# A change to a kernel

A Trainium2 kernel in Tile for eight cores. Each change is traced through the code before it is run; then its result is given, and at the end why.

## The inputs

From the reference program:

~~~python
kernel_name = 'mk_flamingo_gated_d1_seqx_r4_a30753'
~~~

The reference program's inputs, by name, type and shape, before any split over the cores:

~~~text
x: bfloat16 [32, 256, 256]
ctx_1024: bfloat16 [32, 256, 256]
g_xattn: bfloat16 [1]
g_ffn: bfloat16 [1]
L0_xattn_Wq: bfloat16 [256, 1024]
L0_xattn_Wkv: bfloat16 [256, 2048]
L0_xattn_Wout: bfloat16 [1024, 256]
L0_xattn_bout: bfloat16 [256]
L0_ffn_ln1_g: bfloat16 [256]
L0_ffn_ln1_b: bfloat16 [256]
L0_ffn_w1: bfloat16 [1024, 256]
L0_ffn_b1: bfloat16 [1024]
L0_ffn_ln2_g: bfloat16 [1024]
L0_ffn_ln2_b: bfloat16 [1024]
L0_ffn_w2: bfloat16 [256, 1024]
L0_ffn_b2: bfloat16 [256]
~~~

## The kernel

This version passes the check below. Lines that stand in the diff are not repeated here, as marked.

~~~python
import ml_dtypes
import numpy as np
from concourse import mybir
F32 = mybir.dt.float32
BF16 = mybir.dt.bfloat16
FP16 = mybir.dt.float16
AF = mybir.ActivationFunctionType
OP = mybir.AluOpType
AX = mybir.AxisListType
ET = mybir.EngineType
P = 128
D = 256
H = 1024
NT = 8
G = 2
NG = NT // G
MAGIC = 1536.0
LN_EPS = 1e-5
FLOOR = 1e-5
# ... lines 20 to 25 stand in the diff
    ident_bf = nc.inline_tensor(np.eye(P, dtype=ml_dtypes.bfloat16), name="ident_bf")
    ident_hf = nc.inline_tensor(np.eye(P, dtype=np.float16), name="ident_hf")
    x_v = ins["x"][:, :, :].rearrange("b s d -> (b s) d").rearrange("(p j) d -> p j d", p=P)
    c_v = ins["ctx_1024"][:, :, :].rearrange("b s d -> (b s) d").rearrange("(p j) d -> p j d", p=P)
    out_v = (
        out[:, :, :]
        .rearrange("b s d -> (b s) d")
        .rearrange("(r p j) d -> p r (j d)", r=8, p=P)
# ... lines 34 to 42 stand in the diff
        tc.psum_pool(name="psQ", bufs=1) as psQ,
        tc.psum_pool(name="psO", bufs=1) as psO,
    ):
        idb = const.tile([P, P], BF16, name="idb")
        idh = const.tile([P, P], FP16, name="idh")
        wv = const.tile([P, 2, H], BF16, name="wv")
        wo = const.tile([P, 8, D], BF16, name="wo")
        w1 = const.tile([P, 8 * D], BF16, name="w1")
        w2 = const.tile([P, 2 * H], BF16, name="w2")
        xs = [const.tile([P, G * D], BF16, name=f"xs{g}") for g in range(NG)]
# ... lines 53 to 59 stand in the diff
        g1b = const.tile([P, G * D], BF16, name="g1b")
        l1b = const.tile([P, G * D], BF16, name="l1b")
        g2b = const.tile([P, H], BF16, name="g2b")
        l2b = const.tile([P, H], BF16, name="l2b")
        gates = const.tile([P, 2], BF16, name="gates")
        def bcast(k):
# ... lines 66 to 301 stand in the diff
~~~

## The check

Each version is built for the chip and then run in the instruction-level simulator with its race detector on. The run must end, and the outputs must be finite and agree with the reference within bounds. A version can fail by a data race, a semaphore race, a deadlock, NaN or inf, wrong values, a read of memory that it has not written, or a refusal by the build. The simulator fills memory that was never written with NaN and refuses most reads of bytes that still belong to an earlier tile. Tile gives a tile its slot at its first write; tiles of one tag take their slots in the order in which the code first writes them, while other ready work may be reordered; a deadlock over slots is found when the kernel is built.

## Change 1, to the kernel above

~~~diff
--- before.py
+++ after.py
@@ -20,6 +20,65 @@
 def input_shard_spec():
     cores = ("core_a", "core_b", "hbm")
     return {"x": (cores, None, None), "ctx_1024": (cores, None, None)}
+R = dict(
+    gx=3.0, gf=6.0, bo=6.0, b2=10.0, wv0=3.9, wv1=4.6, wo=6.2, w1=8.4, idh=8.0, w2=13.5, b1=12.0, g1=11.0, g2=14.5, l2=15.5,
+    cs0=6.6, xs0=8.9, cs1=10.0, xs1=10.5, cs2=14.5, xs2=15.0, cs3=15.5, xs3=16.0,
+)
+class Graph:
+    def __init__(self):
+        self.ops = []
+        self.by = {}
+    def op(self, name, eng, cost, deps, fn, alloc=None, free=None, ready=0.0, due=None):
+        o = dict(name=name, eng=eng, cost=cost, deps=list(deps), fn=fn, alloc=alloc, free=free, ready=ready, due=due)
+        assert name not in self.by
+        self.ops.append(o)
+        self.by[name] = o
+    def order(self, slots, lat=0.17):
+        succ = {o["name"]: [] for o in self.ops}
+        for o in self.ops:
+            for d in o["deps"]:
+                succ[d].append(o)
+        late = {}
+        def latest(o):
+            if o["name"] not in late:
+                ends = [latest(s) - lat for s in succ[o["name"]]]
+                if o["due"] is not None:
+                    ends.append(o["due"])
+                late[o["name"]] = min(ends, default=1e6) - o["cost"]
+            return late[o["name"]]
+        for o in self.ops:
+            latest(o)
+        clock = {}
+        done = {}
+        have = {k: [0.0] * n for k, n in slots.items()}
+        left = list(self.ops)
+        seq = []
+        while left:
+            best = None
+            for o in left:
+                if any(d not in done for d in o["deps"]):
+                    continue
+                if o["alloc"] and not have[o["alloc"]]:
+                    continue
+                t = max([o["ready"], clock.get(o["eng"], 0.0)] + [done[d] + lat for d in o["deps"]])
+                if o["alloc"]:
+                    t = max(t, min(have[o["alloc"]]) + lat)
+                key = (t, late[o["name"]])
+                if best is None or key < best[0]:
+                    best = (key, o, t)
+            start = best[2]
+            o = best[1]
+            if o["alloc"]:
+                have[o["alloc"]].remove(min(have[o["alloc"]]))
+            end = start + o["cost"]
+            clock[o["eng"]] = end
+            done[o["name"]] = end
+            if o["free"]:
+                have[o["free"]].append(end)
+            left.remove(o)
+            seq.append((start, o))
+        seq.sort(key=lambda p: p[0])
+        return seq
 def kernel(tc, ins, outs):
     nc = tc.nc
     out = outs[0]
@@ -34,9 +93,9 @@
     )
     with (
         tc.sbuf_pool(name="const", bufs=1) as const,
-        tc.sbuf_pool(name="work", bufs=3) as work,
+        tc.sbuf_pool(name="work", bufs=4) as work,
         tc.sbuf_pool(name="xst", bufs=4) as xst,
-        tc.sbuf_pool(name="small", bufs=6) as small,
+        tc.sbuf_pool(name="small", bufs=8) as small,
         tc.psum_pool(name="psU", bufs=2) as psU,
         tc.psum_pool(name="psY", bufs=1) as psY,
         tc.psum_pool(name="psX", bufs=1) as psX,
@@ -53,7 +112,7 @@
         cs = [const.tile([P, G * D], BF16, name=f"cs{g}") for g in range(NG)]
         b1row = const.tile([1, H], BF16, name="b1row")
         borow = const.tile([1, D], BF16, name="borow")
-        bog = const.tile([1, G * D], BF16, name="bog")
+        bog = const.tile([1, D], BF16, name="bog")
         ones1 = const.tile([1, P], BF16, name="ones1")
         onesf = const.tile([P, P], F32, name="onesf")
         b2b = const.tile([P, D], BF16, name="b2b")
@@ -66,236 +125,315 @@
             return ins[k][:].partition_broadcast(P)
         def half(v, g):
             return v[:, g * G : (g + 1) * G, :].rearrange("p j d -> p (j d)")
+        zero = const.tile([P, 512], BF16, name="zero")
+        nc.vector.memset(zero[:], 0.0)
         nc.scalar.preload_act_table(AF.Gelu)
-        nc.sync.dma_start(idb[:], ident_bf[:])
+        wv_v = ins["L0_xattn_Wkv"][:, H : 2 * H].rearrange("(k p) f -> p k f", p=P)
+        wo_v = ins["L0_xattn_Wout"][:, :].rearrange("(k p) f -> p k f", p=P)
+        nc.sync.dma_start(wv[:, :, 0:512], wv_v[:, :, 0:512])
+        nc.scalar.dma_start(idb[:], ident_bf[:])
+        nc.sync.dma_start(wv[:, :, 512:H], wv_v[:, :, 512:H])
         nc.scalar.dma_start(gates[:, 0:1], bcast("g_xattn"))
-        nc.sync.dma_start(wv[:], ins["L0_xattn_Wkv"][:, H : 2 * H].rearrange("(k p) f -> p k f", p=P))
-        nc.scalar.dma_start(wo[:], ins["L0_xattn_Wout"][:, :].rearrange("(k p) f -> p k f", p=P))
+        nc.sync.dma_start(wo[:, 0:4, :], wo_v[:, 0:4, :])
+        nc.scalar.dma_start(wo[:, 4:8, :], wo_v[:, 4:8, :])
         nc.sync.dma_start(cs[0][:], half(c_v, 0))
+        nc.scalar.dma_start(w1[:].rearrange("p (k f) -> p k f", k=8), ins["L0_ffn_w1"][:, :].rearrange("(k p) f -> p k f", p=P))
+        nc.gpsimd.dma_start(borow[:], ins["L0_xattn_bout"][:].partition_broadcast(1))
         nc.sync.dma_start(xs[0][:], half(x_v, 0))
-        nc.gpsimd.dma_start(borow[:], ins["L0_xattn_bout"][:].partition_broadcast(1))
         nc.gpsimd.dma_start(idh[:], ident_hf[:])
-        nc.sync.dma_start(w1[:].rearrange("p (k f) -> p k f", k=8), ins["L0_ffn_w1"][:, :].rearrange("(k p) f -> p k f", p=P))
         for i in range(G):
             nc.gpsimd.dma_start(g1b[:, i * D : (i + 1) * D], bcast("L0_ffn_ln1_g"))
             nc.gpsimd.dma_start(l1b[:, i * D : (i + 1) * D], bcast("L0_ffn_ln1_b"))
-        nc.gpsimd.dma_start(b1row[:], ins["L0_ffn_b1"][:].partition_broadcast(1))
         nc.sync.dma_start(cs[1][:], half(c_v, 1))
         nc.sync.dma_start(xs[1][:], half(x_v, 1))
         nc.gpsimd.dma_start(gates[:, 1:2], bcast("g_ffn"))
         nc.gpsimd.dma_start(b2b[:], bcast("L0_ffn_b2"))
+        nc.gpsimd.dma_start(b1row[:], ins["L0_ffn_b1"][:].partition_broadcast(1))
+        nc.sync.dma_start(w2[:].rearrange("p (k f) -> p k f", k=2), ins["L0_ffn_w2"][:, :].rearrange("(k p) f -> p k f", p=P))
         nc.gpsimd.dma_start(g2b[:], bcast("L0_ffn_ln2_g"))
         nc.gpsimd.dma_start(l2b[:], bcast("L0_ffn_ln2_b"))
-        nc.sync.dma_start(w2[:].rearrange("p (k f) -> p k f", k=2), ins["L0_ffn_w2"][:, :].rearrange("(k p) f -> p k f", p=P))
         for g in range(2, NG):
             nc.sync.dma_start(cs[g][:], half(c_v, g))
             nc.sync.dma_start(xs[g][:], half(x_v, g))
         nc.vector.memset(ones1[:], 1.0)
         nc.vector.memset(onesf[:], 1.0)
+        onesb = const.tile([P, P], BF16, name="onesb")
+        nc.vector.memset(onesb[:], 1.0)
         mhalf = const.tile([P, G], F32, name="mhalf")
         nc.vector.memset(mhalf[:], -0.5)
+        epst = const.tile([P, 1], F32, name="epst")
+        nc.vector.memset(epst[:], LN_EPS)
         tgx = const.tile([P, 1], F32, name="tgx")
-        nc.scalar.activation(tgx[:], gates[:, 0:1], AF.Tanh)
+        tgf = const.tile([P, 1], F32, name="tgf")
+        b2g = const.tile([P, G * D], F32, name="b2g")
         wvT = const.tile([P, 8, D], BF16, name="wvT")
+        M = const.tile([P, 2, D], BF16, name="M")
+        w1T = const.tile([P, 2, H], BF16, name="w1T")
+        w2T = const.tile([P, 8, D], BF16, name="w2T")
+        sc2 = const.tile([P, 1], F32, name="sc2")
+        gr = Graph()
+        op = gr.op
+        V, A, G_, T_ = nc.vector, nc.scalar, nc.gpsimd, nc.tensor
+        st8 = {}
+        def sm(name, w=1):
+            return const.tile([P, w], F32, name=name)
+        def warm():
+            pw = psU.tile([P, 512], F32, tag="U")
+            for _ in range(9):
+                nc.tensor.matmul(pw[:], zero[:, 0:P], zero[:], start=True, stop=True)
+        op("warm", "PE", 3.9, [], warm, alloc="U", free="U")
+        op("tgx", "ACT", 0.1, [], lambda: A.activation(tgx[:], gates[:, 0:1], AF.Tanh), ready=R["gx"])
+        op("tgf", "ACT", 0.1, [], lambda: A.activation(tgf[:], gates[:, 1:2], AF.Tanh), ready=R["gf"])
+        op("bog", "ACT", 0.25, ["tgx"], lambda: A.activation(bog[:], borow[:], AF.Copy, scale=tgx[0:1, :]), ready=R["bo"])
+        for i in range(G):
+            op(f"b2g{i}", "POOL", 0.45, ["tgf"], lambda i=i: G_.tensor_scalar(b2g[:, i * D : (i + 1) * D], b2b[:], tgf[:], 1.0, OP.mult, OP.mult), ready=R["b2"])
         for h in range(2):
-            pt = (psX if h == 0 else psQ).tile([P, 4, D], BF16, tag="T")
-            for i in range(4):
-                for c in range(2):
-                    n = h * 4 + i
-                    nc.tensor.transpose(pt[:, i, c * P : (c + 1) * P], wv[:, c, n * P : (n + 1) * P], idb[:])
-            nc.vector.tensor_copy(wvT[:, h * 4 : h * 4 + 4, :], pt[:])
-        M = const.tile([P, 2, D], BF16, name="M")
-        for c in range(2):
-            pm = psO.tile([P, D], F32, tag="O")
-            for n in range(8):
-                nc.tensor.matmul(pm[:], wvT[:, n, c * P : (c + 1) * P], wo[:, n, :], start=(n == 0), stop=(n == 7))
-            nc.scalar.activation(M[:, c, :], pm[:], AF.Copy, scale=tgx[:])
-        for i in range(G):
-            nc.scalar.activation(bog[:, i * D : (i + 1) * D], borow[:], AF.Copy, scale=tgx[0:1, :])
-        def absmean(w, name):
-            scr = work.tile([P, 2048], BF16, tag="wscr")
-            tot = const.tile([P, 1], F32, name=name + "tot")
-            nc.scalar.activation(scr[:], w[:], AF.Abs, accum_out=tot[:])
-            ps = psO.tile([P, 1], F32, tag="O")
-            nc.tensor.matmul(ps[:], onesf[:], tot[:], start=True, stop=True)
-            mean = const.tile([P, 1], F32, name=name + "mean")
-            nc.vector.tensor_scalar(mean[:], ps[:], 1.0 / (D * H), FLOOR, OP.mult, OP.max)
-            inv = const.tile([P, 1], F32, name=name + "inv")
-            nc.vector.reciprocal(inv[:], mean[:])
-            return mean, inv
-        def ternary(eng, w, inv, name):
-            q = const.tile([P, 2048], FP16, name=name + "q")
-            eng.tensor_scalar(q[:], w[:], inv[:], MAGIC, OP.mult, OP.add)
-            q2 = const.tile([P, 2048], FP16, name=name + "q2")
-            eng.tensor_scalar(q2[:], q[:], MAGIC + 1.0, MAGIC - 1.0, OP.min, OP.max)
-            return q2
-        xT = {}
-        xbs = {}
-        us = {}
-        def xstage(g):
-            pct = psX.tile([P, G, 2, P], BF16, tag="T")
-            for i in range(G):
-                for c in range(2):
-                    nc.tensor.transpose(pct[:, i, c, :], cs[g][:, i * D + c * P : i * D + (c + 1) * P], idb[:])
-            ctT = xst.tile([P, G, 2, P], BF16, tag="ctT")
-            nc.scalar.copy(ctT[:], pct[:])
-            py = psY.tile([P, G * D], F32, tag="Y")
-            for i in range(G):
-                sl = slice(i * D, (i + 1) * D)
-                nc.tensor.matmul(py[:, sl], idb[:], xs[g][:, sl], start=True, stop=False)
-                nc.tensor.matmul(py[:, sl], ones1[:], bog[:, sl], start=False, stop=False)
-                for c in range(2):
-                    nc.tensor.matmul(py[:, sl], ctT[:, i, c, :], M[:, c, :], start=False, stop=(c == 1))
-            st = small.tile([P, G, 6], F32, tag="st")
-            mv = small.tile([P, G, 2], F32, tag="mv")
-            for i in range(G):
-                nc.vector.bn_stats(st[:, i, :], py[:, i * D : (i + 1) * D])
-            for i in range(G):
-                nc.vector.bn_aggr(mv[:, i, :], st[:, i, :])
-            vv = small.tile([P, G], F32, tag="vv")
-            nc.vector.tensor_scalar(vv[:], mv[:, :, 1], 1.0 + LN_EPS, LN_EPS * LN_EPS, OP.mult, OP.add)
-            rr = small.tile([P, G], F32, tag="rr")
-            nc.gpsimd.tensor_tensor(rr[:], vv[:], mhalf[:], OP.pow)
-            xb = xst.tile([P, G * D], F32, tag="xb")
-            nc.vector.tensor_tensor(xb[:], py[:], b2g[:], OP.add)
-            nmr = small.tile([P, G], F32, tag="nmr")
-            nc.vector.scalar_tensor_tensor(nmr[:], mv[:, :, 0], -1.0, rr[:], OP.mult, OP.mult)
-            z = xst.tile([P, G * D], BF16, tag="z")
-            for i in range(G):
-                sl = slice(i * D, (i + 1) * D)
-                nc.scalar.activation(z[:, sl], py[:, sl], AF.Identity, bias=nmr[:, i : i + 1], scale=rr[:, i : i + 1])
-            z2 = xst.tile([P, G * D], BF16, tag="z2")
-            h1 = xst.tile([P, G, D], BF16, tag="h1")
-            nc.vector.tensor_tensor(z2[:], z[:], g1b[:], OP.mult)
-            nc.vector.tensor_tensor(h1[:].rearrange("p a b -> p (a b)"), z2[:], l1b[:], OP.add)
-            am = small.tile([P, G], F32, tag="am")
-            nc.vector.tensor_reduce(am[:], h1[:], AX.X, OP.max, apply_absolute_value=True)
-            amc = small.tile([P, G], F32, tag="amc")
-            nc.vector.tensor_scalar(amc[:], am[:], FLOOR, 1.0 / 127.0, OP.max, OP.mult)
-            s1 = small.tile([P, G], F32, tag="s1")
-            nc.vector.reciprocal(s1[:], amc[:])
-            stp = small.tile([P, G], F32, tag="stp")
-            nc.vector.tensor_scalar(stp[:], amc[:], mw1[:], None, OP.mult)
-            q1 = xst.tile([P, G, D], FP16, tag="q1")
-            hd = xst.tile([P, G, D], BF16, tag="hd")
-            for i in range(G):
-                nc.gpsimd.tensor_scalar(q1[:, i, :], h1[:, i, :], s1[:, i : i + 1], MAGIC, OP.mult, OP.add)
-                nc.gpsimd.tensor_scalar(hd[:, i, :], q1[:, i, :], -MAGIC, stp[:, i : i + 1], OP.add, OP.mult)
-            pht = psX.tile([P, G, 2, P], BF16, tag="T")
-            for i in range(G):
-                for c in range(2):
-                    nc.tensor.transpose(pht[:, i, c, :], hd[:, i, c * P : (c + 1) * P], idb[:])
-            hT = xst.tile([P, G, 2, P], BF16, tag="hT")
-            nc.scalar.copy(hT[:], pht[:])
-            xT[g] = hT
-            xbs[g] = xb
-        def main_a(j):
-            g, i = divmod(j, G)
-            hT = xT[g]
-            pu = psU.tile([P, H], F32, tag="U")
-            for f in range(2):
-                sl = slice(f * 512, (f + 1) * 512)
-                nc.tensor.matmul(pu[:, sl], ones1[:], b1row[:, sl], start=True, stop=False)
-                for c in range(2):
-                    nc.tensor.matmul(pu[:, sl], hT[:, i, c, :], w1T[:, c, sl], start=False, stop=(c == 1))
-            u = work.tile([P, H], BF16, tag="u")
-            su = small.tile([P, 2], F32, tag="su")
-            nc.scalar.activation(u[:], pu[:], AF.Gelu, accum_out=su[:, 0:1])
-            scr = work.tile([P, H], BF16, tag="scr")
-            nc.scalar.activation(scr[:], u[:], AF.Square, scale=1.0 / 32.0, accum_out=su[:, 1:2])
-            nm2 = small.tile([P, 1], F32, tag="nm2")
-            nc.vector.scalar_tensor_tensor(nm2[:], su[:, 0:1], -1.0 / (H * H), su[:, 0:1], OP.mult, OP.mult)
-            var = small.tile([P, 1], F32, tag="var")
-            nc.vector.tensor_scalar(var[:], nm2[:], su[:, 1:2], 0.0, OP.add, OP.max)
-            vae = small.tile([P, 1], F32, tag="vae")
-            nc.vector.tensor_scalar(vae[:], var[:], LN_EPS, None, OP.add)
-            r2 = small.tile([P, 1], F32, tag="r2")
-            nc.gpsimd.tensor_tensor(r2[:], vae[:], mhalf[:, 0:1], OP.pow)
-            me = small.tile([P, 1], F32, tag="me")
-            nc.vector.tensor_scalar(me[:], su[:, 0:1], 1.0 / H, None, OP.mult)
-            t = work.tile([P, H], BF16, tag="t")
-            nc.vector.tensor_scalar(t[:], u[:], me[:], r2[:], OP.subtract, OP.mult)
-            a = work.tile([P, H], BF16, tag="a")
-            nc.gpsimd.tensor_tensor(a[:], t[:], g2b[:], OP.mult)
-            c2 = work.tile([P, H], BF16, tag="c2")
-            nc.vector.tensor_tensor(c2[:], a[:], l2b[:], OP.add)
-            am2 = small.tile([P, 1], F32, tag="am2")
-            nc.vector.tensor_reduce(am2[:], c2[:], AX.X, OP.max, apply_absolute_value=True)
-            ac2 = small.tile([P, 1], F32, tag="ac2")
-            nc.vector.tensor_scalar(ac2[:], am2[:], FLOOR, 1.0 / 127.0, OP.max, OP.mult)
-            s2 = small.tile([P, 1], F32, tag="s2")
-            nc.vector.reciprocal(s2[:], ac2[:])
-            dq = small.tile([P, 1], F32, tag="dq")
-            nc.gpsimd.tensor_scalar(dq[:], ac2[:], sc2[:], 1.0, OP.mult, OP.mult)
-            q2 = work.tile([P, H], FP16, tag="q2")
-            nc.vector.tensor_scalar(q2[:], c2[:], s2[:], MAGIC, OP.mult, OP.add)
-            us[j] = (q2, dq)
-        def main_b(j):
-            g, i = divmod(j, G)
-            q2, dq = us.pop(j)
-            pq = psQ.tile([P, H], FP16, tag="T")
-            for n in range(8):
-                nc.tensor.transpose(pq[:, n * P : (n + 1) * P], q2[:, n * P : (n + 1) * P], idh[:])
-            qT = work.tile([P, H], BF16, tag="qT")
-            nc.scalar.activation(qT[:], pq[:], AF.Copy, bias=-MAGIC)
-            po = psO.tile([P, D], F32, tag="O")
-            for n in range(8):
-                nc.tensor.matmul(po[:], qT[:, n * P : (n + 1) * P], w2T[:, n, :], start=(n == 0), stop=(n == 7))
-            nc.vector.scalar_tensor_tensor(mine[j][:], po[:], dq[:], xbs[g][:, i * D : (i + 1) * D], OP.mult, OP.add)
-        mine = [const.tile([P, D], BF16, name=f"mine{j}") for j in range(NT)]
-        every = [const.tile([P, 8, D], BF16, name=f"every{j}") for j in range(NT)]
-        with tc.collective(
-            replica_groups=[list(range(8))], shared_outs=[e[:] for e in every], sems=NT
-        ) as cc:
-            mw1, inv1 = absmean(w1, "w1")
-            w1q = ternary(nc.vector, w1, inv1, "w1")
-            w1T = const.tile([P, 2, H], BF16, name="w1T")
-            for c in range(2):
-                pt = psQ.tile([P, H], FP16, tag="T")
-                for n in range(8):
-                    nc.tensor.transpose(pt[:, n * P : (n + 1) * P], w1q[:, n * D + c * P : n * D + (c + 1) * P], idh[:])
-                nc.vector.tensor_scalar(w1T[:, c, :], pt[:], -MAGIC, None, OP.add)
-            tgf = const.tile([P, 1], F32, name="tgf")
-            nc.scalar.activation(tgf[:], gates[:, 1:2], AF.Tanh)
-            b2g = const.tile([P, G * D], F32, name="b2g")
-            for i in range(G):
-                nc.gpsimd.tensor_scalar(b2g[:, i * D : (i + 1) * D], b2b[:], tgf[:], 1.0, OP.mult, OP.mult)
-            xstage(0)
-            xstage(1)
-            mw2, inv2 = absmean(w2, "w2")
-            w2q = ternary(nc.gpsimd, w2, inv2, "w2")
-            w2T = const.tile([P, 8, D], BF16, name="w2T")
-            for h in range(2):
-                pt = psQ.tile([P, 4, D], FP16, tag="T")
+            def wv_t(h=h):
+                pt = st8["wvp", h] = psU.tile([P, 4, D], BF16, tag="U", name="pt")
                 for i in range(4):
                     for c in range(2):
                         n = h * 4 + i
-                        nc.tensor.transpose(pt[:, i, c * P : (c + 1) * P], w2q[:, c * H + n * P : c * H + (n + 1) * P], idh[:])
-                nc.scalar.activation(w2T[:, h * 4 : h * 4 + 4, :], pt[:], AF.Copy, bias=-MAGIC)
-            sc2 = const.tile([P, 1], F32, name="sc2")
-            nc.vector.tensor_scalar(sc2[:], mw2[:], tgf[:], None, OP.mult)
-            main_a(0)
-            main_a(1)
-            xstage(2)
-            main_a(2)
-            main_b(0)
-            main_a(3)
-            main_b(1)
-            xstage(3)
-            main_a(4)
-            main_b(2)
-            main_a(5)
-            main_b(3)
-            main_a(6)
-            main_b(4)
-            main_a(7)
-            main_b(5)
-            main_b(6)
-            main_b(7)
+                        T_.transpose(pt[:, i, c * P : (c + 1) * P], wv[:, c, n * P : (n + 1) * P], idb[:])
+            def wv_e(h=h):
+                if h == 0:
+                    V.tensor_copy(wvT[:, 0:4, :], st8["wvp", h][:])
+                else:
+                    A.copy(wvT[:, 4:8, :], st8["wvp", h][:])
+            op(f"wvt{h}", "PE", 0.6, ["warm"], wv_t, alloc="U", ready=R[f"wv{h}"])
+            op(f"wve{h}", "DVE" if h == 0 else "ACT", 0.6 if h == 0 else 0.92, [f"wvt{h}"], wv_e, free="U")
+        for h in range(2):
+            for c in range(2):
+                def pm(h=h, c=c):
+                    if h == 0:
+                        st8["pm", c] = (psO if c == 0 else psY).tile([P, D], F32, tag="O" if c == 0 else "Y", name="pm")
+                    for n in range(h * 4, h * 4 + 4):
+                        T_.matmul(st8["pm", c][:], wvT[:, n, c * P : (c + 1) * P], wo[:, n, :], start=(n == 0), stop=(n == 7))
+                op(f"pm{h}{c}", "PE", 0.5, [f"wve{h}"] + ([f"pm0{c}"] if h else []), pm, alloc=("O" if c == 0 else "Y") if h == 0 else None, ready=R["wo"])
+        for c in range(2):
+            def mev(c=c):
+                if c == 0:
+                    A.activation(M[:, c, :], st8["pm", c][:], AF.Copy, scale=tgx[:])
+                else:
+                    V.tensor_scalar(M[:, c, :], st8["pm", c][:], tgx[:], None, OP.mult)
+            op(f"M{c}", "ACT" if c == 0 else "DVE", 0.4, [f"pm1{c}", "tgx"], mev, free="O" if c == 0 else "Y")
+        def weight(w, src, rdy, dstT):
+            tot = sm(w + "tot", 2)
+            mean = sm(w + "mean")
+            inv = sm(w + "inv")
+            q = const.tile([P, 2048], FP16, name=w + "q")
+            q2 = const.tile([P, 2048], FP16, name=w + "q2")
+            if w == "w1":
+                def aa():
+                    scr = work.tile([P, H], BF16, tag="scr", name="scr")
+                    A.activation(scr[:], src[:, 0:H], AF.Abs, accum_out=tot[:, 0:1])
+                op(w + "a0", "ACT", 1.04, [], aa, ready=rdy)
+                op(w + "a1", "DVE", 1.14, [], lambda: V.tensor_reduce(tot[:, 1:2], src[:, H:], AX.X, OP.add, apply_absolute_value=True), ready=rdy)
+                def msum():
+                    ps = st8[w + "ps"] = psO.tile([P, 1], F32, tag="O", name="ps")
+                    T_.matmul(ps[:], onesf[:], tot[:, 0:1], start=True, stop=False)
+                    T_.matmul(ps[:], onesf[:], tot[:, 1:2], start=False, stop=True)
+                op(w + "s", "PE", 0.7, [w + "a0", w + "a1"], msum, alloc="O")
+                op(w + "mean", "DVE", 0.07, [w + "s"], lambda: V.tensor_scalar(mean[:], st8[w + "ps"][:], 1.0 / (D * H), FLOOR, OP.mult, OP.max), free="O")
+            else:
+                ab = const.tile([P, 2048], BF16, name=w + "ab")
+                def a0():
+                    V.tensor_scalar(ab[:].bitcast(mybir.dt.uint16), src[:].bitcast(mybir.dt.uint16), 0x7FFF, None, OP.bitwise_and)
+                def msum():
+                    ps = st8[w + "ps"] = psQ.tile([P, 512], F32, tag="T", name="ps")
+                    for k in range(4):
+                        T_.matmul(ps[:], onesb[:], ab[:, k * 512 : (k + 1) * 512], start=(k == 0), stop=(k == 3))
+                op(w + "a", "DVE", 0.62, [], a0, ready=rdy)
+                op(w + "s", "PE", 0.9, [w + "a"], msum, alloc="Q")
+                op(w + "r", "DVE", 0.65, [w + "s"], lambda: V.tensor_reduce(tot[:, 0:1], st8[w + "ps"][:], AX.X, OP.add), free="Q")
+                op(w + "mean", "DVE", 0.07, [w + "r"], lambda: V.tensor_scalar(mean[:], tot[:, 0:1], 1.0 / (D * H), FLOOR, OP.mult, OP.max))
+            op(w + "inv", "DVE", 0.07, [w + "mean"], lambda: V.reciprocal(inv[:], mean[:]))
+            for f in range(2):
+                sl = slice(f * H, (f + 1) * H)
+                on_pool = w == "w2"
+                op(f"{w}q{f}", "POOL" if on_pool else "DVE", 0.95 if on_pool else 0.4, [w + "inv"],
+                   lambda sl=sl, e=(G_ if on_pool else V): e.tensor_scalar(q[:, sl], src[:, sl], inv[:], MAGIC, OP.mult, OP.add))
+                op(f"{w}c{f}", "DVE", 0.34, [f"{w}q{f}"], lambda sl=sl: V.tensor_scalar(q2[:, sl], q[:, sl], MAGIC + 1.0, MAGIC - 1.0, OP.min, OP.max))
+            return mean, q2
+        mw1, w1q = weight("w1", w1, R["w1"], w1T)
+        for f in range(2):
+            def w1t(f=f):
+                if f == 0:
+                    st8["w1p"] = psU.tile([P, 2, H], FP16, tag="U", name="w1p")
+                for n in range(f * 4, f * 4 + 4):
+                    for c in range(2):
+                        T_.transpose(st8["w1p"][:, c, n * P : (n + 1) * P], w1q[:, n * D + c * P : n * D + (c + 1) * P], idh[:])
+            op(f"w1t{f}", "PE", 0.6, [f"w1c{f}"] + (["w1t0"] if f else []), w1t, alloc="U" if f == 0 else None, ready=R["idh"])
+        op("w1e0", "DVE", 0.6, ["w1t1"], lambda: V.tensor_scalar(w1T[:, 0, :], st8["w1p"][:, 0, :], -MAGIC, None, OP.add))
+        op("w1e1", "ACT", 0.92, ["w1t1", "w1e0"], lambda: A.activation(w1T[:, 1, :], st8["w1p"][:, 1, :], AF.Copy, bias=-MAGIC), free="U")
+        gr.by["w1e1"]["deps"].remove("w1e0")
+        mw2, w2q = weight("w2", w2, R["w2"], w2T)
+        op("sc2", "DVE", 0.13, ["w2mean", "tgf"], lambda: V.tensor_scalar(sc2[:], mw2[:], tgf[:], None, OP.mult))
+        for h in range(2):
+            def w2t(h=h):
+                pt = st8["w2p", h] = psQ.tile([P, 4, D], FP16, tag="T", name="w2p")
+                for i in range(4):
+                    for c in range(2):
+                        n = h * 4 + i
+                        T_.transpose(pt[:, i, c * P : (c + 1) * P], w2q[:, c * H + n * P : c * H + (n + 1) * P], idh[:])
+            def w2e(h=h):
+                V.tensor_scalar(w2T[:, 4 * h : 4 * h + 4, :], st8["w2p", h][:], -MAGIC, None, OP.add)
+            op(f"w2t{h}", "PE", 0.6, ["w2c0", "w2c1"], w2t, alloc="Q")
+            op(f"w2e{h}", "DVE", 0.6, [f"w2t{h}"], w2e, free="Q")
+        for g in range(NG):
+            def tiles(g=g):
+                d = {}
+                for nm, dt in (("ctT", BF16), ("z", BF16), ("z2", BF16), ("h1", BF16), ("q1", FP16), ("hd", BF16), ("hT", BF16)):
+                    d[nm] = const.tile([P, G * D], dt, name=f"{nm}{g}")
+                d["xb"] = const.tile([P, G * D], F32, name=f"xb{g}")
+                d["st"] = const.tile([P, G, 6], F32, name=f"st{g}")
+                d["mv"] = const.tile([P, G, 2], F32, name=f"mv{g}")
+                for nm in ("vv", "rr", "nmr", "am", "amc", "s1", "stp"):
+                    d[nm] = sm(f"{nm}{g}", G)
+                return d
+            d = st8["x", g] = tiles()
+            def ctp(g=g, d=d):
+                p = d["pct"] = psX.tile([P, G * D], BF16, tag="T", name="pct")
+                for k in range(2 * G):
+                    T_.transpose(p[:, k * P : (k + 1) * P], cs[g][:, k * P : (k + 1) * P], idb[:])
+            def py(g=g, d=d):
+                p = d["py"] = psY.tile([P, G * D], F32, tag="Y", name="py")
+                for i in range(G):
+                    sl = slice(i * D, (i + 1) * D)
+                    T_.matmul(p[:, sl], idb[:], xs[g][:, sl], start=True, stop=False)
+                    T_.matmul(p[:, sl], ones1[:], bog[:], start=False, stop=False)
+                    for c in range(2):
+                        T_.matmul(p[:, sl], d["ctT"][:, i * D + c * P : i * D + (c + 1) * P], M[:, c, :], start=False, stop=(c == 1))
+            def bn(i, d=d):
+                V.bn_stats(d["st"][:, i, :], d["py"][:, i * D : (i + 1) * D])
+            def ag(i, d=d):
+                V.bn_aggr(d["mv"][:, i, :], d["st"][:, i, :])
+            op(f"ctp{g}", "PE", 0.3, [], ctp, alloc="X", ready=R[f"cs{g}"])
+            op(f"ctT{g}", "ACT", 0.5, [f"ctp{g}"], lambda d=d: A.copy(d["ctT"][:], d["pct"][:]), free="X")
+            op(f"py{g}", "PE", 1.1, [f"ctT{g}", "M0", "M1", "bog"], py, alloc="Y", ready=R[f"xs{g}"])
+            for i in range(G):
+                op(f"bn{g}{i}", "DVE", 0.33, [f"py{g}"], lambda i=i, f=bn: f(i))
+            for i in range(G):
+                op(f"ag{g}{i}", "DVE", 0.08, [f"bn{g}{i}"], lambda i=i, f=ag: f(i))
+            op(f"vv{g}", "DVE", 0.08, [f"ag{g}0", f"ag{g}1"], lambda d=d: V.tensor_scalar(d["vv"][:], d["mv"][:, :, 1], 1.0 + LN_EPS, LN_EPS * LN_EPS, OP.mult, OP.add))
+            op(f"rr{g}", "POOL", 0.66, [f"vv{g}"], lambda d=d: G_.tensor_tensor(d["rr"][:], d["vv"][:], mhalf[:], OP.pow))
+            op(f"nmr{g}", "DVE", 0.08, [f"rr{g}"], lambda d=d: V.scalar_tensor_tensor(d["nmr"][:], d["mv"][:, :, 0], -1.0, d["rr"][:], OP.mult, OP.mult))
+            for i in range(G):
+                op(f"zz{g}{i}", "ACT", 0.45, [f"nmr{g}"], lambda i=i, d=d: A.activation(
+                    d["z"][:, i * D : (i + 1) * D], d["py"][:, i * D : (i + 1) * D], AF.Identity,
+                    bias=d["nmr"][:, i : i + 1], scale=d["rr"][:, i : i + 1]))
+            op(f"xb{g}", "DVE", 0.62, [f"py{g}", "b2g0", "b2g1"], lambda d=d: V.tensor_tensor(d["xb"][:], d["py"][:], b2g[:], OP.add))
+            op(f"yf{g}", "NONE", 0.0, [f"zz{g}0", f"zz{g}1", f"xb{g}"], lambda: None, free="Y")
+            op(f"z2{g}", "DVE", 0.34, [f"zz{g}0", f"zz{g}1"], lambda d=d: V.tensor_tensor(d["z2"][:], d["z"][:], g1b[:], OP.mult), ready=R["g1"])
+            op(f"h1{g}", "DVE", 0.34, [f"z2{g}"], lambda d=d: V.tensor_tensor(d["h1"][:], d["z2"][:], l1b[:], OP.add))
+            op(f"am{g}", "DVE", 0.6, [f"h1{g}"], lambda d=d: V.tensor_reduce(d["am"][:], d["h1"][:].rearrange("p (a b) -> p a b", a=G), AX.X, OP.max, apply_absolute_value=True))
+            op(f"amc{g}", "DVE", 0.07, [f"am{g}"], lambda d=d: V.tensor_scalar(d["amc"][:], d["am"][:], FLOOR, 1.0 / 127.0, OP.max, OP.mult))
+            op(f"s1{g}", "DVE", 0.08, [f"amc{g}"], lambda d=d: V.reciprocal(d["s1"][:], d["amc"][:]))
+            op(f"stp{g}", "DVE", 0.13, [f"amc{g}", "w1mean"], lambda d=d: V.tensor_scalar(d["stp"][:], d["amc"][:], mw1[:], None, OP.mult))
+            e, en, ec = (V, "DVE", 0.2) if g == 0 else (G_, "POOL", 0.48)
+            for i in range(G):
+                sl = slice(i * D, (i + 1) * D)
+                op(f"q1{g}{i}", en, ec, [f"s1{g}"], lambda i=i, sl=sl, d=d, e=e: e.tensor_scalar(d["q1"][:, sl], d["h1"][:, sl], d["s1"][:, i : i + 1], MAGIC, OP.mult, OP.add))
+                op(f"hd{g}{i}", en, ec, [f"q1{g}{i}", f"stp{g}"], lambda i=i, sl=sl, d=d, e=e: e.tensor_scalar(d["hd"][:, sl], d["q1"][:, sl], -MAGIC, d["stp"][:, i : i + 1], OP.add, OP.mult))
+            def htp(g=g, d=d):
+                p = d["pht"] = psX.tile([P, G * D], BF16, tag="T", name="pht")
+                for k in range(2 * G):
+                    T_.transpose(p[:, k * P : (k + 1) * P], d["hd"][:, k * P : (k + 1) * P], idb[:])
+            op(f"htp{g}", "PE", 0.3, [f"hd{g}0", f"hd{g}1"], htp, alloc="X")
+            op(f"hT{g}", "ACT", 0.5, [f"htp{g}"], lambda d=d: A.copy(d["hT"][:], d["pht"][:]), free="X")
+        mine = [const.tile([P, D], BF16, name=f"mine{j}") for j in range(NT)]
+        every = [const.tile([P, 8, D], BF16, name=f"every{j}") for j in range(NT)]
+        T_ACT = {0, 2, 4}
+        A_DVE = {6, 7}
+        Q_DVE = {7}
+        STEP = 4.8
+        FIRST = 34.0
+        incs = {}
+        env = {}
+        for j in range(NT):
+            g, i = divmod(j, G)
+            d = st8["x", g]
+            e = st8["t", j] = {}
+            for nm, w in (("su", 2), ("me", 1), ("nm", 1), ("vae", 1), ("r2", 1), ("nmr2", 1), ("am2", 1), ("ac2", 1), ("s2", 1), ("dq", 1)):
+                e[nm] = sm(f"{nm}_{j}", w)
+            def mm1(d=d, e=e, i=i):
+                p = e["pu"] = psU.tile([P, H], F32, tag="U", name="pu")
+                for f in range(2):
+                    sl = slice(f * 512, (f + 1) * 512)
+                    T_.matmul(p[:, sl], ones1[:], b1row[:, sl], start=True, stop=False)
+                    for c in range(2):
+                        T_.matmul(p[:, sl], d["hT"][:, i * D + c * P : i * D + (c + 1) * P], w1T[:, c, sl], start=False, stop=(c == 1))
+            def gelu(e=e):
+                e["u"] = work.tile([P, H], BF16, tag="u", name="u")
+                A.activation(e["u"][:], e["pu"][:], AF.Gelu, accum_out=e["su"][:, 0:1])
+            def square(e=e):
+                scr = work.tile([P, H], BF16, tag="scr", name="scr")
+                A.activation(scr[:], e["u"][:], AF.Square, scale=1.0 / 32.0, accum_out=e["su"][:, 1:2])
+            def tt(e=e, j=j):
+                e["t"] = work.tile([P, H], BF16, tag="t", name="t")
+                if j in T_ACT:
+                    A.activation(e["t"][:], e["u"][:], AF.Identity, bias=e["nmr2"][:], scale=e["r2"][:])
+                else:
+                    V.tensor_scalar(e["t"][:], e["u"][:], e["me"][:], e["r2"][:], OP.subtract, OP.mult)
+            def aa(e=e, j=j):
+                e["a"] = work.tile([P, H], BF16, tag="a", name="a")
+                (V if j in A_DVE else G_).tensor_tensor(e["a"][:], e["t"][:], g2b[:], OP.mult)
+            def cc2(e=e):
+                e["c2"] = work.tile([P, H], BF16, tag="c2", name="c2")
+                V.tensor_tensor(e["c2"][:], e["a"][:], l2b[:], OP.add)
+            def qq2(e=e):
+                e["q2"] = work.tile([P, H], FP16, tag="q2", name="q2")
+                V.tensor_scalar(e["q2"][:], e["c2"][:], e["s2"][:], MAGIC, OP.mult, OP.add)
+            def trq(e=e):
+                p = e["pq"] = psQ.tile([P, H], FP16, tag="T", name="pq")
+                for n in range(8):
+                    T_.transpose(p[:, n * P : (n + 1) * P], e["q2"][:, n * P : (n + 1) * P], idh[:])
+            def qT(e=e, j=j):
+                e["qT"] = work.tile([P, H], BF16, tag="qT", name="qT")
+                if j in Q_DVE:
+                    V.tensor_scalar(e["qT"][:], e["pq"][:], -MAGIC, None, OP.add)
+                else:
+                    A.activation(e["qT"][:], e["pq"][:], AF.Copy, bias=-MAGIC)
+            def mm2(e=e):
+                p = e["po"] = psO.tile([P, D], F32, tag="O", name="po")
+                for n in range(8):
+                    T_.matmul(p[:], e["qT"][:, n * P : (n + 1) * P], w2T[:, n, :], start=(n == 0), stop=(n == 7))
+            def fin(e=e, d=d, i=i, j=j):
+                V.scalar_tensor_tensor(mine[j][:], e["po"][:], e["dq"][:], d["xb"][:, i * D : (i + 1) * D], OP.mult, OP.add)
+            def send(j=j):
+                cc = env["cc"]
+                incs[j] = cc.remote_dma_broadcast_einops(every[j][:], mine[j][:], remote_sem=cc.sems[j], repeat="R p f -> S p R f")
+            op(f"mm1{j}", "PE", 1.5, [f"hT{g}", "w1e0", "w1e1"], mm1, alloc="U", ready=R["b1"])
+            op(f"gelu{j}", "ACT", 1.0, [f"mm1{j}"], gelu, free="U")
+            op(f"sq{j}", "ACT", 1.04, [f"gelu{j}"], square)
+            op(f"me{j}", "DVE", 0.07, [f"gelu{j}"], lambda e=e: V.tensor_scalar(e["me"][:], e["su"][:, 0:1], 1.0 / H, None, OP.mult))
+            op(f"nm{j}", "DVE", 0.13, [f"me{j}"], lambda e=e: V.scalar_tensor_tensor(e["nm"][:], e["me"][:], e["me"][:], epst[:], OP.mult, OP.subtract))
+            op(f"vae{j}", "DVE", 0.13, [f"nm{j}", f"sq{j}"], lambda e=e: V.tensor_scalar(e["vae"][:], e["su"][:, 1:2], e["nm"][:], LN_EPS, OP.subtract, OP.max))
+            op(f"r2{j}", "POOL", 0.52, [f"vae{j}"], lambda e=e: G_.tensor_tensor(e["r2"][:], e["vae"][:], mhalf[:, 0:1], OP.pow))
+            td = [f"r2{j}"]
+            if j in T_ACT:
+                op(f"nmr2{j}", "DVE", 0.13, td, lambda e=e: V.scalar_tensor_tensor(e["nmr2"][:], e["me"][:], -1.0, e["r2"][:], OP.mult, OP.mult))
+                td = [f"nmr2{j}"]
+            op(f"t{j}", "ACT" if j in T_ACT else "DVE", 0.95 if j in T_ACT else 0.46, td, tt)
+            op(f"a{j}", "DVE" if j in A_DVE else "POOL", 0.62 if j in A_DVE else 2.08, [f"t{j}"], aa, ready=R["g2"])
+            op(f"c{j}", "DVE", 0.62, [f"a{j}"], cc2, ready=R["l2"])
+            op(f"amx{j}", "DVE", 1.15, [f"c{j}"], lambda e=e: V.tensor_reduce(e["am2"][:], e["c2"][:], AX.X, OP.max, apply_absolute_value=True))
+            op(f"ac2{j}", "DVE", 0.07, [f"amx{j}"], lambda e=e: V.tensor_scalar(e["ac2"][:], e["am2"][:], FLOOR, 1.0 / 127.0, OP.max, OP.mult))
+            op(f"s2{j}", "DVE", 0.08, [f"ac2{j}"], lambda e=e: V.reciprocal(e["s2"][:], e["ac2"][:]))
+            op(f"dq{j}", "POOL", 0.23, [f"ac2{j}", "sc2"], lambda e=e: G_.tensor_scalar(e["dq"][:], e["ac2"][:], sc2[:], 1.0, OP.mult, OP.mult))
+            op(f"q2{j}", "DVE", 0.42, [f"s2{j}"], qq2)
+            op(f"trq{j}", "PE", 0.55, [f"q2{j}"], trq, alloc="Q", ready=R["idh"])
+            op(f"qT{j}", "DVE" if j in Q_DVE else "ACT", 0.6 if j in Q_DVE else 0.92, [f"trq{j}"], qT, free="Q")
+            op(f"mm2{j}", "PE", 1.0, [f"qT{j}", "w2e0", "w2e1"], mm2, alloc="O")
+            op(f"fin{j}", "DVE", 0.42, [f"mm2{j}", f"dq{j}", f"xb{g}"], fin, free="O", due=FIRST + STEP * j)
+            op(f"send{j}", "POOL", 0.1, [f"fin{j}"], send, due=FIRST + STEP * j + 6.0)
+        seq = gr.order({"U": 2, "Y": 1, "X": 1, "Q": 1, "O": 1})
+        with (
+            tc.collective(replica_groups=[list(range(8))], shared_outs=[e[:] for e in every], sems=NT) as cc,
+            tc.manual_schedule(engines={ET.PE, ET.Activation, ET.DVE, ET.Pool}),
+        ):
+            env["cc"] = cc
+            for _, o in seq:
+                o["fn"]()
             for j in range(NT):
-                inc = cc.remote_dma_broadcast_einops(
-                    every[j][:], mine[j][:], remote_sem=cc.sems[j], repeat="R p f -> S p R f"
-                )
-            for j in range(NT):
-                cc.wait_inc(cc.sems[j], inc, acquire=[every[j][:]])
+                cc.wait_inc(cc.sems[j], incs[j], acquire=[every[j][:]])
                 nc.sync.dma_start(out_v[:, :, j * D : (j + 1) * D], every[j][:])
~~~

### Trace

1. Hunks in order.
   - Adds table `R` and class `Graph`: host-side Python that orders named ops by modelled start time and counts the PSUM slots of tags U, Y, X, Q and O.
   - `work` goes 3→4 bufs and `small` 6→8.
   - `bog` shrinks to `[1, D]`.
   - The body is rewritten: `zero`, `onesb` and `epst` are new; wv and wo load in halves; the x stage keeps const tiles per `g`; abs-mean paths are new; the Gelu variance is reworked; the broadcast is sent per `j`.
   - Emission is in `seq` order under `tc.manual_schedule` for PE, ACT, DVE and Pool, followed by the waits and output DMAs.

2. PSUM space. The largest tile of U is `[P, H]` F32 or `[P, 2, H]` FP16, 4 KiB, two banks; two bufs take 4 banks. Y, X, Q and O take one each: `[P,512]` F32, `[P,512]` BF16, `[P,512]` F32 or `[P,H]` FP16, `[P,256]` F32. That makes 8 of 8 banks. Each `w1p` transpose targets one bank, bank c of the pair.

3. SBUF bytes per partition, with small tiles padded to 32.
   - Identities 512, four weights 16384, xs and cs 8192: 25088.
   - b1row, borow, bog, ones1, onesf, b2b 4352; g1b, l1b, g2b, l2b 6144; gates 32: 35616.
   - zero 1024, onesb 256, four scalars 128, b2g 2048, wvT 4096, M 1024, w1T and w2T 8192, sc2 32: 52416.
   - Weight scalars 192, four FP16 buffers 16384, `w2ab` 4096: 73088.
   - Per g, 7·1024 + 2048 + 64 + 32 + 224 = 9536, times 4: 111232.
   - `mine` 4096, `every` 32768, ten scalars times 8 times 32 = 2560: 150656.
   - `work`: tags scr, u, t, a, c2, q2, qT, so 7·2048·4 = 57344: 208000.
   `xst` and `small` get no tiles any more. The Trainium skill's SBUF page gives about 208 KiB usable; about 4,800 bytes remain.

4. Could `seq` place a consumer before its producer? An op is picked only once its deps are in `done`, with `t >= done[d] + lat`. The smallest `t` is picked each round; clocks only grow and new slots or deps appear later still, so starts never decrease and the stable sort keeps pick order. A slot is taken only after its `free` op was picked. Program order therefore honours every listed dep and every modelled slot.

5. Is each `free` op the last reader of its tile?
   - Y: `yf` follows both `zz` and `xb`; `bn` precedes `zz` through ag, vv, rr, nmr.
   - X: `ctT` and `hT` are sole readers. Q: `w2r`, `w2e` and `qT`. O: `M0`, `w1mean`, `fin`.
   - U: `w1e1` frees `w1p`, but `gr.by["w1e1"]["deps"].remove("w1e0")` lets `w1e0` come later. The remaining users of U are the `mm1` ops, and they list both "w1e0" and "w1e1"; `wvt` is ready at 3.9 and 4.6, before any w1 transpose, whose source is ready at 8.4. The hole closes.

6. Can a slot holder wait for another holder? `pm01` holds Y until `M1`, which needs `wvt1` in U; U is freed by `warm` and `wve0`, neither needing Y. `py` holds Y and needs `b2g` and `rr` from Pool only. `mm2` holds O while `fin` needs `dq`, hence `sc2`, hence `w2s` in Q; Q's holders end on `w2r`, `w2e` or `qT` and need no O. No cycle.

7. `work` tags are not in the slot model. The question is whether `gelu{j+4}` could precede `t{j}` on ACT. gelu4 needs `hT2`, whose Pool ops `q1`/`hd` come after stage 2 gets Y; by the costs `t0` falls several microseconds before gelu4. For the last case, gelu7 needs `hT3` and gelu5's U slot, while `r2` of j=3 has an earlier `late` on Pool than `q1` of g=3. The tags t, a, c2, q2 and qT are read by the next op or two; four bufs cover them. `scr` has no reader. These are estimates from the printed costs, yet the margin is several microseconds.

8. Names. Op names are asserted unique: "nmr2" (g=2) differs from "nmr20", "z2" is not an op alone, "q100" differs from "q20". Const tile names: `z2` (z of g=2) versus `z20`; the per-j scalars carry an underscore. No alias. Loop values are bound by defaults (`d=d, e=e, i=i`); `weight` closes over its own call's locals.

9. w1 mean. ACT Abs sums columns 0:1024 into `tot[:, 0:1]`, DVE sums the rest into `tot[:, 1:2]`; both exist before `w1s`, which accumulates two matmuls with start then stop. The total is the same as the former 2048-wide sum.

10. w2 mean. `V.tensor_scalar(ab...bitcast(uint16), ..., 0x7FFF, None, OP.bitwise_and)` clears the bf16 sign. Is the immediate taken as bits or as fp32 32767.0? The Trainium skill's page on DVE scalar operands says raw-bit mode takes an immediate as a raw 32-bit pattern, and uint16 streams are zero-extended and written back low. How the builder encodes an int is not printed; nothing shown refuses it. `onesb` times `ab` over four 512-column chunks in fp32, then a reduce over 512, gives the total in every partition. `w2tot` column 1 is unwritten and unread.

11. Accumulation. In `py` the i=1 group starts after the i=0 group stopped; the second start clears bits, not data, as the Trainium skill's PSUM page states, so i=0 sums survive. `pm0c` and `pm1c` split one group across ops, with c=0 in O and c=1 in Y, both slots held, so no other start hits the bank. `bog[:]` is `[1,256]`, matching `p[:, sl]`.

12. Variance. `nm = me·me − eps`, `vae = max(su1 − nm, eps)`; su1 is the sum of (u/32)², which is E[u²] for H=1024. So vae is the variance plus eps, floored at eps: positive for pow. `nmr2 = −me·r2` makes the ACT form equal `(u − me)·r2`.

13. Layout. `ctp` copies block k = 2i+c; `py` reads `i*D + c*P`: equal. `hT` is the same. The first half of `wv` covers n = 0..3, used by `wvt0`. No Pool op touches PSUM: b2g, rr, q1, hd, a, dq, r2 and the w2 quantization read SBUF. Every `tensor_tensor` on DVE has at most one PSUM input.

14. Collective. `env["cc"]` is set before any `fn`; each `send` follows `fin{j}`, writes `every[j]` and signals `cc.sems[j]`; `wait_inc` uses `incs[j]` and acquires `every[j]` before the output DMA. One semaphore per j, so no increment can serve another wait. All cores build the same `seq`.

15. Weighing. No certain fault is found. The riskiest places are the fixed engine order over unmodelled `work` slots, closed by `bufs=4` and the Pool-gated `hT`, and the uint16 mask, supported by raw-bit mode; SBUF fits by about 4.7 KiB. The forecast is a pass, the residual risk being a build-time slot deadlock or refusal.

Verdict before the run: it passes the check (chance of passing: 77 in 100).

### Result

The version passed the check.

## Why change 1 passed

A near version read memory that it had not written, or went out of bounds:

~~~text
concourse.bass_interp.WorkerFailure: Worker process crashed during simulation: 1 (exit code 1), 2 (exit code 1), 3 (exit code 1), 4 (exit code 1), 5 (exit code 1), 6 (exit code 1), 7 (exit code 1), 8 (exit code 1)
Worker 1 raised RuntimeError: Attempt to read data for sbuf tensor z21_222 (id: 73) accessed memory that's uninitialized
(The other workers' errors are in this exception's `raised`, and on stderr.)
~~~

From that version to this one:

~~~diff
--- before.py
+++ after.py
@@ -31,4 +31,5 @@
     def op(self, name, eng, cost, deps, fn, alloc=None, free=None, ready=0.0, due=None):
         o = dict(name=name, eng=eng, cost=cost, deps=list(deps), fn=fn, alloc=alloc, free=free, ready=ready, due=due)
+        assert name not in self.by
         self.ops.append(o)
         self.by[name] = o
@@ -67,8 +68,4 @@
                     best = (key, o, t)
             start = best[2]
-            rival = [
-                o for o in left
-                if o["eng"] == best[1]["eng"]
-            ]
             o = best[1]
             if o["alloc"]:
@@ -322,10 +319,10 @@
             op(f"nmr{g}", "DVE", 0.08, [f"rr{g}"], lambda d=d: V.scalar_tensor_tensor(d["nmr"][:], d["mv"][:, :, 0], -1.0, d["rr"][:], OP.mult, OP.mult))
             for i in range(G):
-                op(f"z{g}{i}", "ACT", 0.45, [f"nmr{g}"], lambda i=i, d=d: A.activation(
+                op(f"zz{g}{i}", "ACT", 0.45, [f"nmr{g}"], lambda i=i, d=d: A.activation(
                     d["z"][:, i * D : (i + 1) * D], d["py"][:, i * D : (i + 1) * D], AF.Identity,
                     bias=d["nmr"][:, i : i + 1], scale=d["rr"][:, i : i + 1]))
             op(f"xb{g}", "DVE", 0.62, [f"py{g}", "b2g0", "b2g1"], lambda d=d: V.tensor_tensor(d["xb"][:], d["py"][:], b2g[:], OP.add))
-            op(f"yf{g}", "NONE", 0.0, [f"z{g}0", f"z{g}1", f"xb{g}"], lambda: None, free="Y")
-            op(f"z2{g}", "DVE", 0.34, [f"z{g}0", f"z{g}1"], lambda d=d: V.tensor_tensor(d["z2"][:], d["z"][:], g1b[:], OP.mult), ready=R["g1"])
+            op(f"yf{g}", "NONE", 0.0, [f"zz{g}0", f"zz{g}1", f"xb{g}"], lambda: None, free="Y")
+            op(f"z2{g}", "DVE", 0.34, [f"zz{g}0", f"zz{g}1"], lambda d=d: V.tensor_tensor(d["z2"][:], d["z"][:], g1b[:], OP.mult), ready=R["g1"])
             op(f"h1{g}", "DVE", 0.34, [f"z2{g}"], lambda d=d: V.tensor_tensor(d["h1"][:], d["z2"][:], l1b[:], OP.add))
             op(f"am{g}", "DVE", 0.6, [f"h1{g}"], lambda d=d: V.tensor_reduce(d["am"][:], d["h1"][:].rearrange("p (a b) -> p a b", a=G), AX.X, OP.max, apply_absolute_value=True))
~~~

Emission order here depends on name-keyed dictionaries: `Graph.order` decides readiness by `any(d not in done for d in o["deps"])`. It could most easily have broken if two ops shared a name.

In the near version the ACT ops were named `f"z{g}{i}"` and the DVE op `f"z2{g}"`. For g=2, i=1 the first gives `z21`; for g=1 the second gives `z21` as well (likewise `z20`). One op finishing therefore set `done` for both. `h1{g}` at g=1 depends on `z21`, so the ACT op of g=2 could satisfy it before the DVE op of g=1 had been emitted. The message fits: it names tile `z21_222`, the `z2` tile of g=1 from `name=f"{nm}{g}"`, read uninitialized. The message names no reader, but in the printed code `h1` of g=1 is the only op that reads that tile.

This version names the ACT ops `zz{g}{i}`, updates the deps of `yf` and `z2`, and adds `assert name not in self.by`, which stops any remaining duplicate while the host code builds the graph. The deciding rule comes from the code: a dep counts as met by name, and emission order decides whether the write precedes the read.

The trace in hindsight. The forecast was right. Steps 4 and 8 together decided it: order follows the listed deps, and op names are asserted unique. Step 8 listed pairs such as "nmr2" and "nmr20" but did not say what a shared name would do to `done`. The byte sum recounts to 208000 with about 4,800 left, and the PSUM count to 8 banks. Step 7 rested on times estimated from the ready times in `R` and the costs of the ops; the passing run shows no slot deadlock was found at build. Step 10 left open how the builder encodes `0x7FFF`; the pass shows the mask builds and gives values within bounds in the simulator, and settles nothing about the chip.

To carry over. When host code orders instructions through a dictionary of formatted names, expand every name pattern over its index ranges and look for two that yield the same string, since a collision lets one op's completion release another op's reader.
